# A change to a kernel

A Trainium2 kernel in raw Bass. Each change is traced through the code before it is run; then its result is given, and at the end why.

## The inputs

From the reference program:

~~~python
kernel_name = 'mk_conv_attn_hybrid_d2_conv_nchw512_r4_80571e'
~~~

The reference program's inputs, by name, type and shape:

~~~text
x: float32 [8, 128, 32, 32]
L0_conv_w_proj: float32 [128, 384]
L0_conv_b_proj: float32 [384]
L0_conv_w_out: float32 [128, 128]
L0_conv_b_out: float32 [128]
L1_attn_Wq: float32 [128, 128]
L1_attn_Wk: float32 [128, 128]
L1_attn_Wv: float32 [128, 128]
L1_ffn_Wr: float32 [128, 8]
L1_ffn_br: float32 [8]
L1_ffn_W1: float32 [8, 128, 512]
L1_ffn_b1: float32 [8, 512]
L1_ffn_W2: float32 [8, 512, 128]
L1_ffn_b2: float32 [8, 128]
~~~

## The kernel

This version passes the check below. Parts that the changes do not touch are left out, as marked.

~~~python
import concourse.bass as bass
from concourse import mybir
from contextlib import ExitStack
F32 = mybir.dt.float32
BF16 = mybir.dt.bfloat16
I32 = mybir.dt.int32
U32 = mybir.dt.uint32
ALU = mybir.AluOpType
ACT = mybir.ActivationFunctionType
AX = mybir.AxisListType
B, C, N = 8, 128, 1024
HEADS, DH = 8, 16
G = 2
HG = HEADS // G
GROWS = HG * DH
P = 128
KT = N // P
HALF = N // 2
TILES = B * KT
QK_SCALE = DH ** -0.5
Q_THRESH, K_THRESH, V_THRESH, MASK_THRESH = 0.25, 0.25, 0.3, 0.1
LN_EPS = 1e-5
E, HID = 8, 512
HC = HID // P
PARTS = 3
RUN_A = (0, 0, 3)
RUNS_B = [(0, 1, 2), (0, 2, 1)]
A, BB = 0, 64
RUN_ROWS = DH * 3
MROWS = 2
STEPS = UNITS = B * G
QB = HG * KT // 2
STACK_BUFS, TWIN_BUFS = 3, 2
STACK_DMAS, TWIN_DMAS = 9, 6
LEAD_DMAS = 4
BLOCKS = 2 * KT
S_BANKS, M_BANKS = 4, 3
S_KINDS = ("score", "proj", "v", "bias", "back", "mturn", "out")
M_KINDS = ("max", "oturn")
PROBS = 4
COPY_AT = (KT, 0)
AHEAD_FIRST, AHEAD_MAX = 22, 26
OUTS = 4
ROUNDS = ((0, 4), (1, 5), (2, 0), (3, 1), (4, 2), (5, 3))
def side_jobs(s):
    b, g = s // G, s % G
    jobs = [(10 if g == 0 else 26 - BLOCKS, "oturn", (s, 0))]
    if s:
        jobs.append((2, "oturn", (s - 1, 1)))
    for n in (0, 1):
        q = 2 * s + 1 + n
        if q < 2 * UNITS:
            jobs.append((5 if q == 1 else 4 + 8 * n, "mturn", (q,)))
    if g == 0:
        if b + 1 < B:
            jobs += [(at, "proj", (b + 1, n)) for n, at in enumerate((0, 1, 3, 5))]
        if b:
            jobs += [(6, "back", (b - 1, 1)), (8, "out", (b - 1, 2)), (9, "out", (b - 1, 3))]
        else:
            jobs.append((7, "bias", ()))
    else:
        if b + 1 < B:
            jobs += [(6, "v", (b + 1, 0)), (8, "v", (b + 1, 1))]
        jobs += [(13, "back", (b, 0)), (14, "out", (b, 0)), (15, "out", (b, 1))]
    return jobs
def job_order():
    placed = []
    def put(at, kind, args):
        placed.append((at, len(placed), kind, args))
    m = AHEAD_FIRST
    for t in range(STEPS * BLOCKS):
        maxima = min(2, 2 * UNITS * QB - m)
        put(10 * t, "block", (t // BLOCKS, t % BLOCKS, m, maxima))
        put(10 * t + 12, "pv", (t // BLOCKS, t % BLOCKS))
        m += maxima
        if t % 2 and m < 2 * t + 2 + AHEAD_MAX and maxima:
            for n in range(2):
                put(10 * t + 7, "solo", (m + n,))
            m += 2
    for s in range(STEPS):
        for at, kind, args in side_jobs(s):
            t = s * BLOCKS + at
            put(10 * t + 4, kind, args)
            if kind == "out":
                put(10 * t + 23, "stats", args)
                put(10 * t + 42, "aggr", args)
    t = 10 * STEPS * BLOCKS + 20
    for n, (kind, args) in enumerate([("oturn", (STEPS - 1, 1)), ("back", (B - 1, 1)),
                                      ("out", (B - 1, 2)), ("out", (B - 1, 3)), ("stats", (B - 1, 2)),
                                      ("stats", (B - 1, 3)), ("aggr", (B - 1, 2)), ("aggr", (B - 1, 3))]):
        put(t + n + 30, kind, args)
    placed.sort(key=lambda j: j[:2])
    first = [("proj", (0, n)) for n in range(4)] + [("v", (0, n)) for n in range(2)]
    first += [("solo", (n,)) for n in range(QB + 1)] + [("mturn", (0,))]
    first += [("solo", (n,)) for n in range(QB + 1, AHEAD_FIRST)]
    return first + [j[2:] for j in placed]
def halves(job):
    kind, args = job
    if kind == "solo":
        return [(("max", (args[0], tile)), tile, 1) for tile in range(2)]
    if kind != "block":
        return []
    s, j, m, maxima = args
    met, out = set(), []
    for pair in ROUNDS:
        for tile, n in enumerate(pair):
            use = ("score", (s, 4 * j + n)) if n < HG else ("max", (m + n - HG, tile))
            if n < HG + maxima:
                out.append((use, tile, int(n >= HG or use in met)))
            met.add(use)
    return out
def filled_by(job):
    kind, args = job
    return [job] if kind in S_KINDS + M_KINDS else [use for use, _, last in halves(job) if last]
def begun_by(job):
    kind, args = job
    return [job] if kind in S_KINDS + M_KINDS else [use for use, _, last in halves(job) if use[0] == "max" or not last]
ORDER = job_order()
USES = [use for job in ORDER for use in begun_by(job)]
S_USE = {use: n for n, use in enumerate(u for u in USES if u[0] in S_KINDS)}
M_USE = {use: n for n, use in enumerate(u for u in USES if u[0] in M_KINDS)}
def fill_counts():
    counts, so_far = {}, {}
    for job in ORDER:
        tiles = {use: tile for use, tile, last in halves(job) if last}
        for use in filled_by(job):
            by = (use[0] in S_KINDS, tiles.get(use, 0))
            so_far[by] = so_far.get(by, 0) + 1
            counts[use] = by[1], so_far[by]
    return counts
FILL = fill_counts()
def last_maxima(q):
    last = {}
    for m in range(QB * q, QB * (q + 1)):
        for half in range(2):
            n = M_USE["max", (m, half)]
            last[n % M_BANKS] = max(last.get(n % M_BANKS, (0,)), (n, ("max", (m, half))))
    return [use for _, use in sorted(last.values())]
def stack_dmas(u):
    return STACK_DMAS * (u // STACK_BUFS + 1) - (LEAD_DMAS if u % STACK_BUFS == 0 else 0)
def twin_dmas(u):
    return TWIN_DMAS * (u // TWIN_BUFS + 1) - (LEAD_DMAS if u % TWIN_BUFS == 0 else 0)
def proj_place(n):
    return 1 - n // 2, n % 2
def attention_kernel(nc, sb, psum, sem, x, w_proj, b_proj, w_out, b_out, t_all, mv, ident, identb, parts_dram,
                     load_more):
    xp = [sb(f"xp{i}", [P, N], F32) for i in range(2)]
    xr = sb("xr", [P, N], F32)
    w_all = sb("w_all", [C, 3 * C], F32)
    w_qk = [sb(f"w_qk{s}", [C, P], F32) for s in range(2)]
    b_qk = [sb(f"b_qk{s}", [P, 1], F32) for s in range(2)]
    b_q = sb("b_q", [P, 1], F32)
    b_v = sb("b_v", [P, 1], F32)
    w_o = sb("w_o", [P, C], F32)
    b_o = sb("b_o", [P, 1], F32)
    b_sum = sb("b_sum", [P, 1], F32)
    full = [[sb(f"full{s}{h}", [P, HALF], F32) for h in range(2)] for s in range(2)]
    rest = sb("rest", [P, HALF], F32)
    parts = [sb(f"parts{s}", [P, PARTS, N], BF16) for s in range(2)]
    stack_q = [sb(f"stack_q{i}", [P, 2, HG, HALF], BF16) for i in range(STACK_BUFS)]
    stack_k = [sb(f"stack_k{i}", [P, HG, N], BF16) for i in range(STACK_BUFS)]
    twin_q = [sb(f"twin_q{i}", [RUN_ROWS, 2, HG, HALF], BF16) for i in range(TWIN_BUFS)]
    twin_k = [sb(f"twin_k{i}", [RUN_ROWS, HG, HALF], BF16) for i in range(TWIN_BUFS)]
    v_sb = [sb(f"v_sb{i}", [P, KT, HEADS, 32], F32) for i in range(2)]
    probs = sb("probs", [P, PROBS, HG, HALF], F32)
    neg_half = [sb(f"neg_half{i}", [P, 2, QB], F32) for i in range(2)]
    neg_max = [sb(f"neg_max{i}", [P, QB], F32) for i in range(2)]
    m_parts = [sb(f"m_parts{i}", [P, MROWS, QB], BF16) for i in range(2)]
    m_rows = [sb(f"m_rows{i}", [MROWS * QB, P], BF16) for i in range(2)]
    o_sb = sb("o_sb", [P, 2, HALF], F32)
    inv = [sb(f"inv{i}", [P, KT // 2, HG], F32) for i in range(2)]
    o_t = sb("o_t", [P, KT, C], F32)
    o_n = sb("o_n", [P, 2, HALF], F32)
    stats = sb("stats_a", [P, KT, 6], F32)
    scratch = sb("scratch", [P, 1], F32)
    ring = [psum(f"ring{i}", [P, HALF], F32) for i in range(S_BANKS)]
    slot = [psum(f"slot{i}", [P, HALF], F32) for i in range(M_BANKS)]
    acc = psum("acc", [P, HALF], F32)
    s_w = sem("s_w")
    s_b = [sem(f"s_b{i}") for i in range(2)]
    s_bq = sem("s_bq")
    s_wo = sem("s_wo")
    s_x = [sem(f"s_x{i}") for i in range(2)]
    s_xr = sem("s_xr")
    s_xb = sem("s_xb")
    s_made = sem("s_made")
    s_const = sem("s_const")
    s_ones = sem("s_ones")
    s_perm = sem("s_perm")
    s_fill = [sem(f"s_fill{i}") for i in range(2)]
    s_empty = [sem(f"s_empty{i}") for i in range(S_BANKS)]
    m_fill = [sem(f"m_fill{i}") for i in range(2)]
    m_empty = [sem(f"m_empty{i}") for i in range(M_BANKS)]
    s_early = sem("s_early")
    s_chain = sem("s_chain")
    s_split = sem("s_split")
    s_put = [sem(f"s_put{i}") for i in range(3)]
    s_parts = sem("s_parts")
    s_lead = sem("s_lead")
    s_twin = [sem(f"s_twin{i}") for i in range(TWIN_BUFS)]
    s_stack = [sem(f"s_stack{i}") for i in range(STACK_BUFS)]
    s_least = sem("s_least")
    s_mcast = sem("s_mcast")
    s_mp = sem("s_mp")
    s_mrow = [sem(f"s_mrow{i}") for i in range(2)]
    s_begun = [sem(f"s_begun{i}") for i in range(2)]
    s_pv = sem("s_pv")
    s_osb = sem("s_osb")
    s_inv = sem("s_inv")
    s_stat = sem("s_stat")
    s_aggr = sem("s_aggr")
    N_CONST = 4
    PARTS_DMAS = 2 * G
    PUT_DMAS = (2, 3, 2)
    def wait_filled(eng, use):
        by, count = FILL[use]
        eng.wait_ge((s_fill if use[0] in S_KINDS else m_fill)[by], count)
    def wait_taken(eng, use):
        if use[0] in S_KINDS:
            n = S_USE[use]
            eng.wait_ge(s_empty[n % S_BANKS], n // S_BANKS + 1)
        else:
            n = M_USE[use]
            eng.wait_ge(m_empty[n % M_BANKS], n // M_BANKS + 1)
    def block_parts(n):
        s, half = proj_place(n)
        cols = slice(half * HALF, (half + 1) * HALF)
        return full[s][half], [parts[s][:, c if s == 0 else PARTS - 1 - c, cols] for c in range(PARTS)]
    RUNS_AT_A = [(A, *RUN_A)]
    RUNS_AT_B = [(BB, *RUNS_B[0]), (BB + 2 * DH, *RUNS_B[1])]
    RUNS_TWIN = [(0, *RUNS_B[0]), (2 * DH, *RUNS_B[1])]
    def load_q(eng, dst, b, g, runs, halves, done):
        for row, cq, _, n in runs:
            for half in halves:
                eng.dma_start(dst[row:row + n * DH, half, :, :],
                              parts_dram[b % 2, 0, g, cq:cq + n].rearrange("c (d h) n -> (c d) h n", d=DH)
                              [:, :, half * HALF:(half + 1) * HALF]).then_inc(done, 16)
    def load_k(eng, dst, b, g, runs, done, keys=N):
        for row, _, ck, n in runs:
            eng.dma_start(dst[row:row + n * DH, :, :],
                          parts_dram[b % 2, 1, g, ck:ck + n].rearrange("c (d h) n -> (c d) h n", d=DH)
                          [:, :, 0:keys]).then_inc(done, 16)
    with nc.Block() as block:
        @block.sync
        def _(sp):
            def put(b, s, g, c0, n, cols, done):
                sp.dma_start(parts_dram[b % 2, s, g, c0:c0 + n].rearrange("c r n -> r c n")[:, :, cols],
                             parts[s][g * GROWS:(g + 1) * GROWS, c0:c0 + n, cols]).then_inc(done, 16)
            def put_parts(b):
                sp.wait_ge(s_split, b * 4 + 4)
                for s in (1, 0):
                    for g in range(G):
                        put(b, s, g, 0, PARTS, slice(0, N), s_parts)
                sp.wait_ge(s_parts, b * (16 * PARTS_DMAS))
            def load_stack(u):
                i, b, g = u % STACK_BUFS, u // G, u % G
                if u >= STACK_BUFS:
                    wait_filled(sp, ("score", (u - STACK_BUFS, 4 * BLOCKS - 1)))
                else:
                    sp.wait_ge(s_ones, u + 1)
                load_k(sp, stack_k[i], b, g, RUNS_AT_B + RUNS_AT_A, s_stack[i])
                load_q(sp, stack_q[i], b, g, RUNS_AT_B + RUNS_AT_A, (0, 1), s_stack[i])
            def load_twin(u):
                i, b, g = u % TWIN_BUFS, u // G, u % G
                if u >= TWIN_BUFS:
                    wait_filled(sp, ("max", (2 * QB * (u - TWIN_BUFS + 1) - 1, 0)))
                load_k(sp, twin_k[i], b, g, RUNS_TWIN, s_twin[i], HALF)
                load_q(sp, twin_q[i], b, g, RUNS_TWIN, (0, 1), s_twin[i])
            def put_max_rows(q):
                u, half = q // 2, q % 2
                wait_taken(sp, ("mturn", (q,)))
                for r in range(MROWS):
                    sp.dma_start(stack_q[u % STACK_BUFS][RUN_ROWS + r:RUN_ROWS + r + 1, half, :, :]
                                 .rearrange("r h (k n) -> r (h k) n", n=P),
                                 m_rows[half][r * QB:(r + 1) * QB, :]).then_inc(s_mrow[half], 16)
# ... lines 276 to 287 left out
            sp.wait_ge(s_early, 6)
            put(0, 1, 0, 1, 2, slice(0, N), s_put[0])
            put(0, 0, 0, 0, 2, slice(0, HALF), s_put[0])
            sp.wait_ge(s_put[0], 16 * PUT_DMAS[0])
            load_k(sp, stack_k[0], 0, 0, RUNS_AT_B, s_lead)
            load_k(sp, twin_k[0], 0, 0, RUNS_TWIN, s_lead, HALF)
            sp.wait_ge(s_early, 8)
            put(0, 0, 0, 0, 2, slice(HALF, N), s_put[1])
            sp.wait_ge(s_split, 4)
            put(0, 1, 0, 0, 1, slice(0, N), s_put[1])
            put(0, 0, 0, 2, 1, slice(0, N), s_put[1])
            sp.wait_ge(s_put[1], 16 * PUT_DMAS[1])
            load_q(sp, stack_q[0], 0, 0, RUNS_AT_B, (1,), s_stack[0])
# ... lines 301 to 304 left out
            for s in (1, 0):
                put(0, s, 1, 0, PARTS, slice(0, N), s_put[2])
            sp.wait_ge(s_put[2], 16 * PUT_DMAS[2])
            load_stack(1)
            put_max_rows(0)
            load_twin(1)
            for b in range(B):
# ... lines 312 to 329 left out
                if b == 1:
                    load_more(sp)
        @block.gpsimd
        def _(pool):
            pool.memset(ident[:, :], 0.0).then_inc(s_made, 1)
# ... lines 335 to 339 left out
            def ones_rows(i):
                pool.memset(stack_k[i][32:64, :, :], 1.0).then_inc(s_ones, 1)
            def max_parts(q):
                i = q % 2
                pool.wait_ge(s_least, q + 1)
                if q >= 2:
                    wait_filled(pool, ("mturn", (q - 2,)))
                pool.tensor_copy(m_parts[i][:, 0, :], neg_max[i][:, :]).then_inc(s_mcast, 1)
                pool.wait_ge(s_mcast, q + 1)
                pool.tensor_tensor(m_parts[i][:, 1, :], neg_max[i][:, :], m_parts[i][:, 0, :],
                                   ALU.subtract).then_inc(s_mp, 1)
# ... lines 351 to 379 left out
            for b in range(B):
# ... lines 381 to 392 left out
                if b + 1 < B:
                    max_parts(4 * b + 4)
        @block.tensor
        def _(pe):
            def free_bank(use):
                if use[0] in S_KINDS:
                    n = S_USE[use]
                    if n >= S_BANKS:
                        pe.wait_ge(s_empty[n % S_BANKS], n // S_BANKS)
                    return ring[n % S_BANKS]
                n = M_USE[use]
                if n >= M_BANKS:
                    pe.wait_ge(m_empty[n % M_BANKS], n // M_BANKS)
                return slot[n % M_BANKS]
            def unit_ready(q, k):
                u = q // 2
                if q == 0 and k == 0:
                    pe.wait_ge(s_lead, 2 * LEAD_DMAS * 16)
                elif k == 0 and (q % 2 == 0 or q == 1):
                    pe.wait_ge(s_stack[u % STACK_BUFS], 16 * stack_dmas(u))
                    pe.wait_ge(s_twin[u % TWIN_BUFS], 16 * twin_dmas(u))
            def maximum(out, m, half):
                q, k = m // QB, m % QB
                u, qhalf, h, qt = q // 2, q % 2, k // (KT // 2), k % (KT // 2)
                cols = slice(qt * P, (qt + 1) * P)
                if half:
                    rows = slice(BB, BB + RUN_ROWS)
                    return pe.matmul(out[:, :], stack_q[u % STACK_BUFS][rows, qhalf, h, cols],
                                     stack_k[u % STACK_BUFS][rows, h, HALF:N], start=True, stop=True)
                return pe.matmul(out[:, :], twin_q[u % TWIN_BUFS][:, qhalf, h, cols],
                                 twin_k[u % TWIN_BUFS][:, h, :], start=True, stop=True)
            def score(out, s, i, base, start):
                j, h = i // HG, i % HG
                half, kt = j // KT, j % KT
                rows = slice(base, base + RUN_ROWS + (MROWS if base == A else 0))
                return pe.matmul(out[:, :], stack_k[s % STACK_BUFS][rows, h, kt * P:(kt + 1) * P],
                                 stack_q[s % STACK_BUFS][rows, half, h, :], start=start, stop=not start)
            begun = [0, 0]
            first = {}
            def rounds(job):
                if job[0] == "block":
                    s, j = job[1][:2]
                    if j % KT == 0:
# ... lines 436 to 469 left out
            for job in ORDER:
                kind, args = job
                if kind in ("stats", "aggr"):
                    continue
                if kind in ("block", "solo"):
                    rounds(job)
                    continue
# ... lines 477 to 522 left out
                elif kind == "out":
# ... lines 524 to 532 left out
                    mm.then_inc(s_fill[0], 1)
        @block.scalar
        def _(act):
            def copy_out(s, half):
                act.wait_ge(s_pv, s * BLOCKS + (half + 1) * KT)
                if s:
                    wait_filled(act, ("oturn", (s - 1, half)))
                act.activation(o_sb[:, half, :], acc[:, :], ACT.Copy).then_inc(s_osb, 1)
            def exp(use):
                s, i = use[1]
                j, h, n = i // HG, i % HG, S_USE[use]
                if h == 0 and s * BLOCKS + j >= PROBS:
                    act.wait_ge(s_pv, s * BLOCKS + j - PROBS + 1)
                if h == 0 and s == 0 and j < PROBS:
                    act.wait_ge(s_split, 4)
                wait_filled(act, use)
                act.activation(probs[:, j % PROBS, h, :], ring[n % S_BANKS][:, :],
                               ACT.Exp).then_inc(s_empty[n % S_BANKS], 1)
# ... lines 551 to 557 left out
            for job in ORDER:
                kind, args = job
                if kind == "block":
                    for use in filled_by(job):
                        if use[0] == "score":
# ... lines 563 to 594 left out
                elif kind == "v":
                    b, half = args
                    if b >= 2:
                        act.wait_ge(s_pv, (b - 1) * G * BLOCKS)
                    wait_filled(act, use)
                    act.activation(v_sb[b % 2][:, half * (KT // 2):(half + 1) * (KT // 2), :, 0:DH]
# ... lines 601 to 616 left out
                elif kind == "out":
# ... lines 618 to 620 left out
                    act.activation(t_all[:, first:first + 2, :].rearrange("p q c -> p (q c)"),
                                   ps[:, 0:2 * C], ACT.Copy).then_inc(emptied, 1)
        @block.vector
        def _(dve):
            def maximum(use):
                m, half = use[1]
                q, k = m // QB, m % QB
                n = M_USE[use]
                if q >= 2 and k == 0:
                    dve.wait_ge(s_mp, q - 1)
                wait_filled(dve, use)
                dve.tensor_reduce(neg_half[q % 2][:, half, k:k + 1], slot[n % M_BANKS][:, :], AX.X, ALU.max,
                                  negate=True).then_inc(m_empty[n % M_BANKS], 1)
            def least(q):
                for use in last_maxima(q):
                    wait_taken(dve, use)
                dve.tensor_tensor(neg_max[q % 2][:, :], neg_half[q % 2][:, 0, :], neg_half[q % 2][:, 1, :],
                                  ALU.min).then_inc(s_least, 1)
# ... lines 639 to 650 left out
            for job in ORDER:
                kind, args = job
                if kind in ("block", "solo"):
                    for use in filled_by(job):
                        if use[0] == "max":
                            maximum(use)
                            q = use[1][0] // QB
                            if use == last_maxima(q)[-1]:
                                least(q)
                elif kind == "oturn":
                    s, half = args
                    b, g = s // G, s % G
                    use, n = job, M_USE[job]
                    heads = slot[n % M_BANKS][:, :].rearrange("p (k h d) -> p k h d", h=HG, d=32)
                    if b and g == 0:
                        wait_filled(dve, ("back", (b - 1, half)))
                    wait_filled(dve, use)
                    dve.reciprocal(inv[half][:, :, :], heads[:, :, :, DH]).then_inc(s_inv, 1)
                    dve.wait_ge(s_inv, 2 * s + half + 1)
                    dve.tensor_tensor(o_t[:, half * (KT // 2):(half + 1) * (KT // 2), g * GROWS:(g + 1) * GROWS]
                                      .rearrange("p k (h d) -> p k h d", d=DH), heads[:, :, :, 0:DH],
                                      inv[half][:, :, :].unsqueeze(3).broadcast_to([P, KT // 2, HG, DH]),
                                      ALU.mult).then_inc(m_empty[n % M_BANKS], 1)
                elif kind == "stats":
                    b, k = args
                    wait_taken(dve, ("out", (b, k)))
                    if b:
                        dve.wait_ge(s_aggr, OUTS * (b - 1) + k + 1)
                    for t in range(2 * k, 2 * k + 2):
                        last = dve.bn_stats(stats[:, t, :], t_all[:, b * KT + t, :])
                    last.then_inc(s_stat, 1)
                elif kind == "aggr":
                    b, k = args
                    dve.wait_ge(s_stat, OUTS * b + k + 1)
                    for t in range(2 * k, 2 * k + 2):
                        last = dve.bn_aggr(mv[:, b * KT + t, :], stats[:, t, :])
                    last.then_inc(s_aggr, 1)
def tile_of(ap, n):
    return ap[:, bass.ds(n, 1), :].rearrange("p a s -> p (a s)")
RING = 6
MASKS = [(m, lo, min(lo + HALF, N)) for m in range(KT) for lo in range((m + 1) * P, N, HALF)]
SCORES = [("diag", 0)] + [("mask", i) for i in range(6)] + [("diag", 1)] + [("mask", i) for i in range(6, len(MASKS))]
ROW = C + 1
REGION = (TILES + 1) * P
SLOTS = TILES + E - 1
FILLERS = E + SLOTS - TILES
def round_jobs(r):
    jobs = []
    spikes = []
    if r + 1 < B:
        spikes = [("spike", r + 1, (s, half)) for s in range(2) for half in range(2)]
        spikes += [("spike_v", r + 1, j) for j in range(2)]
    if 0 <= r < B:
        for i, (kind, n) in enumerate(SCORES):
            jobs.append((kind, r, n))
            if i % 2 and spikes:
                jobs.append(spikes.pop(0))
    jobs += spikes
    if r >= 1:
        jobs += [("turn2", r - 1, j) for j in range(2)]
    if r + 2 < B:
        jobs += [("turn", r + 2, j) for j in range(2)]
    if r >= 1:
        jobs.append(("logit", r - 1, None))
    if 0 <= r < B:
        jobs += [("count", r, j) for j in range(2)]
    if r >= 1:
        jobs.append(("sum", r - 1, None))
    return jobs
STAGE = [("turn", 0, j) for j in range(2)]
STAGE += [job for r in range(-1, B + 1) for job in round_jobs(r)]
IN_RING = [job for job in STAGE if job[0] not in ("logit", "sum")]
PLACE = {job: n for n, job in enumerate(IN_RING)}
def taker(job):
    return "dve" if job[0] in ("spike", "spike_v", "diag", "count") else "act"
def taken_counts():
    done, counts = {"act": 0, "dve": 0}, {}
    for job in IN_RING:
        done[taker(job)] += 1
        counts[job] = done[taker(job)]
    return counts
TAKEN = taken_counts()
POOL_Z = 4
def middle_kernel(nc, sb, psum, sem, w_raw, s_raw, wr, br, t_all, z_all, mv, ident, rows_in, tails, p_max, gain, slot_expert,
                  slot_start, slot_row, tail_row, s_sent, s_tail, s_table, load_weights):
    w_t = sb("w_t", [P, 3, C], F32)
    w_r = sb("w_r", [P, E], F32)
    b_r = sb("b_r", [1, KT, E], F32)
    one_row = sb("one_row", [1, P], F32)
    std1 = sb("std1", [P, TILES], F32)
    rstd1 = sb("rstd1", [P, TILES], F32)
    shift1 = sb("shift1", [P, TILES], F32)
    stats = sb("stats", [P, KT, 6], F32)
    mv2 = sb("mv2", [P, TILES, 2], F32)
    std2 = sb("std2", [P, TILES], F32)
    rstd2 = sb("rstd2", [P, TILES], F32)
    shift2 = sb("shift2", [P, TILES], F32)
    z = [sb(f"z{i}", [P, KT, C], F32) for i in range(2)]
    zt = [sb(f"zt{i}", [P, N], F32) for i in range(2)]
    zt2 = [sb(f"zt2_{i}", [P, N], F32) for i in range(2)]
    spikes = [[sb(f"spikes{i}{s}", [P, N], BF16) for s in range(2)] for i in range(2)]
    spikes_v = [sb(f"spikes_v{i}", [P, KT, C], BF16) for i in range(2)]
    diag = [sb(f"diag{i}", [P, KT, P], BF16) for i in range(2)]
    mask = [sb(f"mask{i}", [P, KT, N], BF16) for i in range(2)]
    causal = sb("causal", [P, P], BF16)
    before = sb("before", [P, P], BF16)
    ones = sb("ones", [P, P], BF16)
    rank = sb("rank", [P, E], F32)
    chosen = [sb(f"chosen{i}", [P, KT + 1, E], BF16) for i in range(2)]
    logit = sb("logit", [P, KT, E], F32)
    prob = sb("prob", [P, KT, E], F32)
    work = sb("work", [P, KT, E], F32)
    place = sb("place", [P, KT, E], F32)
    col = [sb(f"col{i}", [P, KT], F32) for i in range(4)]
    run = [sb(f"run{i}", [P, E], F32) for i in range(2)]
    pos = sb("pos", [P, TILES], U32)
    region = sb("region", [P, E], F32)
    n_e = sb("n_e", [P, E], I32)
    tiles_i = sb("tiles_i", [P, E], I32)
    tiles_e = sb("tiles_e", [P, E], F32)
    end_e = sb("end_e", [P, E], F32)
    gap_e = sb("gap_e", [P, E], F32)
    ones_e = sb("ones_e", [P, E], F32)
    slot_no = sb("slot_no", [P, SLOTS], F32)
    slot_f = sb("slot_f", [P, SLOTS], F32)
    past = sb("past", [P, SLOTS, E], F32)
    bank = [psum(f"bank{i}", [P, HALF], F32) for i in range(RING)]
    ps_logit = psum("ps_logit", [P, KT * E], F32)
    ps_sum = psum("ps_sum", [P, (KT + 1) * E], F32)
    s_w = sem("m_w")
    s_c = sem("m_c")
    s_cut = sem("m_cut")
    s_wt = sem("m_wt")
    s_wc = sem("m_wc")
    s_var1 = sem("m_var1")
    s_std1 = sem("m_std1")
    s_rstd1 = sem("m_rstd1")
    s_shift1 = sem("m_shift1")
    s_z0 = sem("m_z0")
    s_za = sem("m_za")
    s_zp = sem("m_zp")
    s_fill = sem("m_fill")
    s_taken = {"act": sem("m_act"), "dve": sem("m_dve")}
    s_stat = sem("m_stat")
    s_aggr = sem("m_aggr")
    s_var2 = sem("m_var2")
    s_std2 = sem("m_std2")
    s_rstd2 = sem("m_rstd2")
    s_shift2 = sem("m_shift2")
    s_z2 = sem("m_z2")
    s_logit = sem("m_logit")
    s_less = sem("m_less")
    s_exp = sem("m_exp")
    s_chosen = sem("m_chosen")
    s_sum = sem("m_sum")
    s_pos = sem("m_pos")
    s_v = sem("m_v")
    N_CONST = 11
    def wait_filled(eng, job):
        eng.wait_ge(s_fill, PLACE[job] + 1)
    def wait_taken(eng, job):
        eng.wait_ge(s_taken[taker(job)], TAKEN[job])
    def bank_of(job):
        return bank[PLACE[job] % RING]
    with nc.Block() as block:
        @block.sync
        def _(sp):
            sp.dma_start(w_r[:, :], wr).then_inc(s_w, 16)
            sp.dma_start(b_r[:, :, :], br.unsqueeze(0).unsqueeze(0).broadcast_to([1, KT, E])).then_inc(s_w, 16)
            load_weights(sp)
            sp.wait_ge(s_cut, 4)
            sp.dma_start(rows_in[E * REGION:E * REGION + (FILLERS - E) * P, :].rearrange("(i p) c -> p i c", p=P),
                         tails[:, E:FILLERS, :]).then_inc(s_tail, 16)
            for e in range(E):
                sp.wait_ge(s_pos, B + 1)
                row = sp.value_load(tail_row[0:1, e:e + 1], min_val=0, max_val=E * REGION - P)
                sp.dma_start(rows_in[bass.ds(row, P), :], tails[:, e, :]).then_inc(s_tail, 16)
        @block.gpsimd
        def _(pool):
            def fill(ap, value):
                pool.memset(ap, value).then_inc(s_c, 1)
            def count_up(ap, pattern, base, channel):
                pool.iota(ap, pattern, base=base, channel_multiplier=channel,
                          allow_small_or_imprecise_dtypes=True).then_inc(s_c, 1)
            fill(causal[:, :], 1.0)
            fill(before[:, :], 1.0)
            fill(one_row[:, :], 1.0)
            pool.wait_ge(s_c, 3)
            pool.affine_select(out=causal[:, :], in_=causal[:, :], compare_op=ALU.is_ge, fill=0.0, base=0,
                               pattern=[[1, P]], channel_multiplier=-1).then_inc(s_cut, 1)
            pool.affine_select(out=before[:, :], in_=before[:, :], compare_op=ALU.is_gt, fill=0.0, base=0,
                               pattern=[[1, P]], channel_multiplier=-1).then_inc(s_cut, 1)
            def z_of(b):
                if b >= 2:
                    wait_filled(pool, ("turn", b - 2, 0))
                for k in range(POOL_Z):
                    t = b * KT + k
                    pool.tensor_scalar(z[b % 2][:, k, :], t_all[:, t, :], mv[:, t:t + 1, 0], rstd1[:, t:t + 1],
                                       ALU.subtract, ALU.mult).then_inc(s_zp, 1)
            def scatter(b):
                pool.wait_ge(s_pos, b + 1)
                pool.wait_ge(s_z2, (b + 1) * KT)
                for t in range(b * KT, (b + 1) * KT):
                    pool.indirect_dma_start(rows_in, bass.IndirectOffsetOnAxis(ap=pos[:, t:t + 1], axis=0),
                                            z_all[:, t, :], None).then_inc(s_sent, 16)
            pool.wait_ge(s_rstd1, 1)
            z_of(1)
            fill(ones[:, :], 1.0)
            fill(ones_e[:, :], 1.0)
            for i in range(2):
                fill(chosen[i][:, KT, :], 0.0)
            count_up(rank[:, :], [[-1, E]], E, 0)
            count_up(region[:, :], [[REGION, E]], 0, 0)
            count_up(slot_no[:, :], [[1, SLOTS]], 0, 0)
            z_of(2)
            count_up(z_all[:, :, C].bitcast(I32), [[P, TILES]], 0, 1)
            for b in range(3, B):
                z_of(b)
                if b == 3:
                    pool.memset(tails[:, :, :], 0.0).then_inc(s_cut, 1)
                    pool.wait_ge(s_cut, 3)
                    pool.iota(tails[:, :, C].bitcast(I32), [[P, FILLERS]], base=B * N, channel_multiplier=1,
                              allow_small_or_imprecise_dtypes=True).then_inc(s_cut, 1)
                    pool.wait_ge(s_c, N_CONST)
                if b >= 4:
                    scatter(b - 4)
            for b in range(B - 4, B):
                scatter(b)
        @block.tensor
        def _(pe):
            pe.wait_ge(s_raw, 48)
            for n in range(3):
                mm = pe.transpose(bank[RING - 1][:, n * C:(n + 1) * C], w_raw[:, n, :], ident[:, :])
            mm.then_inc(s_wt, 1)
            pe.wait_ge(s_wc, 1)
            def free_bank(job):
                n = PLACE[job]
                if n >= RING:
                    wait_taken(pe, IN_RING[n - RING])
                return bank_of(job)
            def turn(job):
                _, b, j = job
                if b == 0:
                    pe.wait_ge(s_z0, 4 * j + 4)
                elif j == 0:
                    pe.wait_ge(s_zp, b * POOL_Z)
                else:
                    pe.wait_ge(s_za, b * (KT - POOL_Z))
                out = free_bank(job)
                for q in range(4):
                    mm = pe.transpose(out[:, q * P:(q + 1) * P], z[b % 2][:, j * 4 + q, :], ident[:, :])
                mm.then_inc(s_fill, 1)
            def turn2(job):
                _, b, j = job
                pe.wait_ge(s_z2, b * KT + 4 * j + 4)
                out = free_bank(job)
                for q in range(4):
                    mm = pe.transpose(out[:, q * P:(q + 1) * P], z_all[:, b * KT + j * 4 + q, 0:C], ident[:, :])
                mm.then_inc(s_fill, 1)
            def spike(job):
                _, b, (s, half) = job
                wait_taken(pe, ("turn", b, half))
                out = free_bank(job)
                pe.matmul(out[:, :], w_t[:, s, :], zt[b % 2][:, half * HALF:(half + 1) * HALF],
                          start=True, stop=True).then_inc(s_fill, 1)
            def spike_v(job):
                _, b, j = job
                out = free_bank(job)
                for q in range(4):
                    tok = j * 4 + q
                    mm = pe.matmul(out[:, q * C:(q + 1) * C], zt[b % 2][:, tok * P:(tok + 1) * P], w_t[:, 2, :],
                                   start=True, stop=True)
                mm.then_inc(s_fill, 1)
            def score(job):
                _, b, i = job
                m, lo, hi = MASKS[i]
                out = free_bank(job)
                pe.matmul(out[:, 0:hi - lo], spikes[b % 2][1][:, m * P:(m + 1) * P], spikes[b % 2][0][:, lo:hi],
                          start=True, stop=True).then_inc(s_fill, 1)
            def on_diagonal(job):
                _, b, j = job
                if j == 0:
                    for s in range(2):
                        for half in range(2):
                            wait_taken(pe, ("spike", b, (s, half)))
                out = free_bank(job)
                for q in range(4):
                    cols = slice((j * 4 + q) * P, (j * 4 + q + 1) * P)
                    mm = pe.matmul(out[:, q * P:(q + 1) * P], spikes[b % 2][1][:, cols], spikes[b % 2][0][:, cols],
                                   start=True, stop=True)
                mm.then_inc(s_fill, 1)
            def count(job):
                _, b, j = job
                wait_taken(pe, ("diag", b, j))
                wait_taken(pe, ("mask", b, (4, len(MASKS) - 1)[j]))
                wait_taken(pe, ("spike_v", b, j))
                out = free_bank(job)
                for q in range(4):
                    l = j * 4 + q
                    for m in range(l + 1):
                        keys = diag[b % 2][:, l, :] if m == l else mask[b % 2][:, m, l * P:(l + 1) * P]
                        mm = pe.matmul(out[:, q * C:(q + 1) * C], keys, spikes_v[b % 2][:, m, :],
                                       start=(m == 0), stop=(m == l))
                mm.then_inc(s_fill, 1)
            def logits(b):
                for j in range(2):
                    wait_taken(pe, ("turn2", b, j))
                if b:
                    pe.wait_ge(s_less, b)
                out = ps_logit
                pe.matmul(out[:, :], one_row[:, :], b_r[:, :, :].rearrange("o k e -> o (k e)"), start=True, stop=False)
                for k in range(KT):
                    mm = pe.matmul(out[:, k * E:(k + 1) * E], zt2[b % 2][:, k * P:(k + 1) * P], w_r[:, :],
                                   start=False, stop=(k == KT - 1))
                mm.then_inc(s_logit, 1)
            def sums(b):
                pe.wait_ge(s_chosen, b + 1)
                if b:
                    pe.wait_ge(s_pos, b)
                flat = chosen[b % 2][:, :, :].rearrange("p t e -> p (t e)")
                out = ps_sum
                pe.matmul(out[:, :], before[:, :], flat, start=True, stop=False)
                for d in range(1, KT + 1):
                    mm = pe.matmul(out[:, d * E:(KT + 1) * E], ones[:, :], flat[:, 0:(KT + 1 - d) * E],
                                   start=False, stop=(d == KT))
                mm.then_inc(s_sum, 1)
            do = {"turn": turn, "turn2": turn2, "spike": spike, "spike_v": spike_v, "mask": score, "diag": on_diagonal, "count": count}
            for job in STAGE:
                kind, b, _ = job
                if kind == "logit":
                    if b == 0:
                        pe.wait_ge(s_w, 32)
                        pe.wait_ge(s_c, 3)
                    logits(b)
                elif kind == "sum":
                    if b == 0:
                        pe.wait_ge(s_c, N_CONST)
                        pe.wait_ge(s_cut, 2)
                    sums(b)
                else:
                    do[kind](job)
        @block.scalar
        def _(act):
            def turned(job, to, last):
                _, b, j = job
                wait_filled(act, job)
                if b >= 2:
                    last(b - 2)
                act.activation(to[b % 2][:, j * HALF:(j + 1) * HALF], bank_of(job)[:, :],
                               ACT.Copy).then_inc(s_taken["act"], 1)
            def masked(job):
                _, b, i = job
                m, lo, hi = MASKS[i]
                if b >= 2 and i == 0:
                    for j in range(2):
                        wait_filled(act, ("count", b - 2, j))
                wait_filled(act, job)
                act.activation(mask[b % 2][:, m, lo:hi], bank_of(job)[:, 0:hi - lo],
                               ACT.Sign).then_inc(s_taken["act"], 1)
            def z_of(b):
                if b >= 2:
                    wait_filled(act, ("turn", b - 2, 1))
                for k in range(POOL_Z, KT):
                    t = b * KT + k
                    act.activation(z[b % 2][:, k, :], t_all[:, t, :], ACT.Identity, bias=shift1[:, t:t + 1],
                                   scale=rstd1[:, t:t + 1]).then_inc(s_za, 1)
            def z2_of(b):
                act.wait_ge(s_shift2, b + 1)
                for t in range(b * KT, (b + 1) * KT):
                    act.activation(z_all[:, t, 0:C], t_all[:, t, :], ACT.Identity, bias=shift2[:, t:t + 1],
                                   scale=rstd2[:, t:t + 1]).then_inc(s_z2, 1)
            def root2(b):
                act.wait_ge(s_var2, b + 1)
                cols = slice(b * KT, (b + 1) * KT)
                act.activation(std2[:, cols], std2[:, cols], ACT.Sqrt).then_inc(s_std2, 1)
            def exp(b):
                act.wait_ge(s_less, b + 1)
                act.activation(prob[:, :, :], logit[:, :, :], ACT.Exp).then_inc(s_exp, 1)
            act.wait_ge(s_wt, 1)
            act.activation(w_t[:, :, :], bank[RING - 1][:, 0:3 * C].rearrange("p (n c) -> p n c", n=3),
                           ACT.Copy).then_inc(s_wc, 1)
            act.wait_ge(s_var1, 1)
            act.activation(std1[:, :], std1[:, :], ACT.Sqrt).then_inc(s_std1, 1)
            act.wait_ge(s_shift1, 1)
            z_of(1)
            for job in STAGE:
                kind, b, args = job
                if kind == "mask":
                    masked(job)
                    if args == 3 and b:
                        root2(b - 1)
                    if args == 7 and b:
                        z2_of(b - 1)
                elif kind == "turn":
                    turned(job, zt, lambda back: wait_filled(act, ("spike_v", back, 1)))
                    if args == 1 and 1 <= b < B - 1:
                        z_of(b + 1)
# ... lines 1048 to 1052 left out
                elif kind == "logit":
                    exp(b)
        @block.vector
        def _(dve):
            steps = [0]
            def step(instruction):
                steps[0] += 1
                instruction.then_inc(s_v, 1)
                dve.wait_ge(s_v, steps[0])
            def over_e(column):
                return column.unsqueeze(2).broadcast_to([P, KT, E])
            def over_t(row):
                return row.unsqueeze(1).broadcast_to([P, KT, E])
            def taken(instruction):
                instruction.then_inc(s_taken["dve"], 1)
            def spiked(job):
                _, b, (s, half) = job
                if b >= 2 and s == 0 and half == 0:
                    wait_filled(dve, ("mask", b - 2, len(MASKS) - 1))
                    wait_filled(dve, ("diag", b - 2, 1))
                wait_filled(dve, job)
                taken(dve.tensor_scalar(spikes[b % 2][s][:, half * HALF:(half + 1) * HALF], bank_of(job)[:, :],
                                        (Q_THRESH, K_THRESH)[s], None, ALU.is_ge))
            def spiked_v(job):
                _, b, j = job
                if b >= 2:
                    wait_filled(dve, ("count", b - 2, 1))
                wait_filled(dve, job)
                taken(dve.tensor_scalar(spikes_v[b % 2][:, j * 4:j * 4 + 4, :],
                                        bank_of(job)[:, :].rearrange("p (q c) -> p q c", c=C), V_THRESH, None,
                                        ALU.is_ge))
            def on_diagonal(job):
                _, b, j = job
                if b >= 2:
                    wait_filled(dve, ("count", b - 2, j))
                wait_filled(dve, job)
                taken(dve.scalar_tensor_tensor(out=diag[b % 2][:, j * 4:j * 4 + 4, :],
                                               in0=bank_of(job)[:, :].rearrange("p (q k) -> p q k", k=P),
                                               scalar=MASK_THRESH, in1=causal[:, :].unsqueeze(1).broadcast_to([P, 4, P]),
                                               op0=ALU.is_gt, op1=ALU.mult))
            def counted(job):
                _, b, j = job
                tiles = t_all[:, b * KT + j * 4:b * KT + j * 4 + 4, :]
                wait_filled(dve, job)
                taken(dve.tensor_tensor(tiles, tiles, bank_of(job)[:, :].rearrange("p (q c) -> p q c", c=C), ALU.add))
# ... lines 1098 to 1112 left out
            def inverse2(b):
                cols = slice(b * KT, (b + 1) * KT)
                dve.wait_ge(s_std2, b + 1)
                dve.reciprocal(rstd2[:, cols], std2[:, cols]).then_inc(s_rstd2, 1)
                dve.wait_ge(s_rstd2, b + 1)
                dve.scalar_tensor_tensor(out=shift2[:, cols], in0=mv2[:, cols, 0], scalar=-1.0, in1=rstd2[:, cols],
                                         op0=ALU.mult, op1=ALU.mult).then_inc(s_shift2, 1)
            def less_max(b):
                dve.wait_ge(s_logit, b + 1)
                seen = ps_logit[:, :].rearrange("p (t e) -> p t e", e=E)
                step(dve.tensor_reduce(col[0][:, :], seen, AX.X, ALU.max))
                dve.tensor_tensor(logit[:, :, :], seen, over_e(col[0][:, :]), ALU.subtract).then_inc(s_less, 1)
            def choose(b):
# ... lines 1126 to 1131 left out
                step(dve.tensor_tensor(place[:, :, :], work[:, :, :], over_e(most), ALU.is_ge))
                step(dve.tensor_tensor(work[:, :, :], place[:, :, :], over_t(rank[:, :]), ALU.mult))
                step(dve.tensor_reduce(col[3][:, :], work[:, :, :], AX.X, ALU.max))
                if b >= 2:
# ... lines 1136 to 1138 left out
            def positions(b):
                dve.wait_ge(s_sum, b + 1)
                so_far = region if b == 0 else run[b % 2]
                seen = ps_sum[:, :].rearrange("p (t e) -> p t e", e=E)
                step(dve.tensor_tensor(place[:, :, :], seen[:, 0:KT, :], over_t(so_far[:, :]), ALU.add))
                step(dve.tensor_tensor(work[:, :, :], place[:, :, :], chosen[b % 2][:, 0:KT, :], ALU.mult))
                step(dve.tensor_tensor(run[(b + 1) % 2][:, :], seen[:, KT, :], so_far[:, :], ALU.add))
                step(dve.tensor_reduce(col[0][:, :], work[:, :, :], AX.X, ALU.add))
                dve.tensor_copy(pos[:, b * KT:(b + 1) * KT], col[0][:, :]).then_inc(s_pos, 1)
            def table():
                total = run[B % 2]
                dve.tensor_copy(tail_row[:, :], total[:, :]).then_inc(s_pos, 1)
                step(dve.tensor_tensor(n_e[:, :], total[:, :], region[:, :], ALU.subtract))
                step(dve.tensor_scalar(tiles_i[:, :], n_e[:, :], P - 1, None, ALU.add))
                step(dve.tensor_scalar(tiles_i[:, :], tiles_i[:, :], 7, None, ALU.arith_shift_right))
# ... lines 1154 to 1208 left out
def expert_kernel(nc, sb, psum, sem, weights, s_ew, s_sent, s_tail, s_table, s_told, ident, slot_expert, slot_start,
# ... lines 1210 to 1212 left out
    X_RING, Y_RING = 8, 4
# ... lines 1214 to 1230 left out
    GROUP = 4
    def groups():
        return [(s, min(GROUP, SLOTS - s)) for s in range(0, SLOTS, GROUP)]
    def wait_told(eng, s):
        eng.wait_ge(s_told[s % Y_RING], 16 * (s // Y_RING + 1))
    with nc.Block() as block:
        @block.sync
        def _(sp):
            regs = [sp.alloc_register(f"row{k}") for k in range(GROUP)]
            sp.wait_ge(s_table, 2)
            for s0, n in groups():
# ... lines 1242 to 1246 left out
                for j in range(n):
# ... lines 1248 to 1251 left out
                    sp.dma_start(x_in[:, s % X_RING, :], rows_in[bass.ds(row[j], P), :]).then_inc(s_x[s % X_RING], 16)
        @block.gpsimd
        def _(pool):
            for s in range(SLOTS):
                pool.wait_ge(s_y, s + 1)
                pool.wait_ge(s_x[s % X_RING], 16 * (s // X_RING + 1))
                pool.indirect_dma_start(rows_tok, bass.IndirectOffsetOnAxis(
                    ap=x_in[:, s % X_RING, C:C + 1].bitcast(U32), axis=0), y[:, s % Y_RING, :],
                    None).then_inc(s_told[s % Y_RING], 16)
        @block.tensor
        def _(pe):
            regs = [pe.alloc_register(f"start{k}") for k in range(GROUP)]
            def turn(s):
                pe.wait_ge(s_x[s % X_RING], 16 * (s // X_RING + 1))
                if s >= 2:
                    pe.wait_ge(s_xt, s - 1)
                pe.transpose(ps_x[s % 2][:, 0:P], x_in[:, s % X_RING, 0:C], ident[:, :]).then_inc(s_turn, 1)
            def up(s):
                pe.wait_ge(s_w1, s + 1)
                pe.wait_ge(s_xt, s + 1)
                if s >= 2:
                    pe.wait_ge(s_gelu, s - 1)
                for k in range(HC):
                    mm = pe.matmul(ps_h[s % 2][:, k * P:(k + 1) * P], w1_of[:, s % 2, k * P:(k + 1) * P],
                                   xt[:, s % 2, :], start=True, stop=True)
                mm.then_inc(s_up, 1)
            def down(s, start):
                pe.wait_ge(s_gelu, s + 1)
                if s >= 2:
                    pe.wait_ge(s_y, s - 1)
                for k in range(HC):
                    mm = pe.matmul(ps_y[s % 2][:, 0:C], hid_t[:, s % 2, k * P:(k + 1) * P],
                                   w2_flat[:, bass.ds(start + k * C, C)], start=(k == 0), stop=(k == HC - 1))
                mm.then_inc(s_down, 1)
# ... lines 1286 to 1290 left out
            for s0, n in groups():
                pe.load(regs[0:n], slot_start[0:1, s0:s0 + n])
                start = [pe.snap(regs[j], min_val=0, max_val=(E - 1) * HID) for j in range(n)]
                for j in range(n):
# ... lines 1295 to 1299 left out
                    down(s, start[j])
        @block.scalar
        def _(act):
            for s in range(SLOTS):
                act.wait_ge(s_up, s + 1)
                if s >= 2:
                    act.wait_ge(s_down, s - 1)
                for k in range(HC):
                    last = act.activation(hid_t[:, s % 2, k * P:(k + 1) * P], ps_h[s % 2][:, k * P:(k + 1) * P], ACT.Gelu,
                                          bias=b1_of[:, s % 2, k:k + 1])
                last.then_inc(s_gelu, 1)
        @block.vector
        def _(dve):
            regs = [dve.alloc_register(f"expert{k}") for k in range(GROUP + 2)]
            def weights_of(s, e):
                if s >= 2:
                    dve.wait_ge(s_up, s - 1)
                    dve.wait_ge(s_gelu, s - 1)
                dve.tensor_copy(b1_of[:, s % 2, :], tile_of(b1_sb, e))
                dve.tensor_copy(w1_of[:, s % 2, :], tile_of(w1_sb, e)).then_inc(s_w1, 1)
            def copy_xt(s):
                dve.wait_ge(s_turn, s + 1)
                dve.tensor_copy(xt[:, s % 2, :], ps_x[s % 2][:, 0:P]).then_inc(s_xt, 1)
            def result(s, e):
                dve.wait_ge(s_down, s + 1)
                if s >= Y_RING:
                    wait_told(dve, s - Y_RING)
                dve.tensor_tensor(y[:, s % Y_RING, :], ps_y[s % 2][:, 0:C], tile_of(b2_sb, e), ALU.add).then_inc(s_y, 1)
# ... lines 1328 to 1341 left out
def result_kernel(nc, sb, psum, sem, z_all, t_all, gain, ident, rows_tok, s_told, out):
    RINGS, Y_RING = 4, 4
# ... lines 1344 to 1350 left out
    def load(eng, n):
        for t in range(4 * n, 4 * n + 1):
            eng.dma_start(z_all[:, 4 * n:4 * n + 4, 0:C],
                          rows_tok[4 * n * P:(4 * n + 4) * P, :].rearrange("(t p) c -> p t c", p=P)).then_inc(s_back[n], 16)
    def all_told(eng):
        for r in range(Y_RING):
            eng.wait_ge(s_told[r], 16 * len(range(r, SLOTS, Y_RING)))
    with nc.Block() as block:
        @block.vector
        def _(dve):
            for t in range(TILES):
                dve.wait_ge(s_back[t // 4], 16)
                dve.scalar_tensor_tensor(out=t_all[:, t, :], in0=z_all[:, t, 0:C], scalar=gain[:, t:t + 1],
                                         in1=t_all[:, t, :], op0=ALU.mult, op1=ALU.add).then_inc(s_add, 1)
        @block.tensor
        def _(pe):
            for n in range(2 * B):
                pe.wait_ge(s_add, 4 * (n + 1))
                if n >= RINGS:
                    pe.wait_ge(s_oc, n - RINGS + 1)
                for q in range(4):
                    mm = pe.transpose(ps[n % RINGS][:, q * P:(q + 1) * P], t_all[:, 4 * n + q, :], ident[:, :])
                mm.then_inc(s_ot, 1)
        @block.scalar
        def _(act):
            all_told(act)
            for n in range(1, 2 * B, 2):
                load(act, n)
            for n in range(2 * B):
                act.wait_ge(s_ot, n + 1)
                if n >= RINGS:
                    act.wait_ge(s_out[n % RINGS], 16 * (n // RINGS))
                act.activation(out_t[:, n % RINGS, :], ps[n % RINGS][:, :], ACT.Copy).then_inc(s_oc, 1)
        @block.sync
        def _(sp):
            all_told(sp)
            for n in range(0, 2 * B, 2):
                load(sp, n)
            for n in range(2 * B):
                sp.wait_ge(s_oc, n + 1)
                sp.dma_start(out[n // 2, :, n % 2 * HALF:(n % 2 + 1) * HALF],
                             out_t[:, n % RINGS, :]).then_inc(s_out[n % RINGS], 16)
            for r in range(RINGS):
                sp.wait_ge(s_out[r], 16 * len(range(r, 2 * B, RINGS)))
def build(nc, x, w_proj, b_proj, w_out, b_out, wq, wk, wv, wr, br, w1, b1, w2, b2, out):
    rows_in = nc.dram_tensor("rows_in", [E * REGION + (FILLERS - E) * P, ROW], F32).ap()
    rows_tok = nc.dram_tensor("rows_tok", [B * N + FILLERS * P, C], F32).ap()
    parts_dram = nc.dram_tensor("parts_dram", [2, 2, G, 3, GROWS, N], BF16).ap()
    def allocators(ctx):
        return (lambda n, s, d: ctx.enter_context(nc.sbuf_tensor(n, s, d)),
                lambda n, s, d: ctx.enter_context(nc.psum_tensor(n, s, d)),
                lambda n: ctx.enter_context(nc.semaphore(n)))
# ... lines 1403 to 1410 left out
        def load_raw(sp):
            for n, w in enumerate((wq, wk, wv)):
                sp.dma_start(w_raw[:, n, :], w).then_inc(s_raw, 16)
# ... lines 1414 to 1433 left out
        def load_weights(sp):
            sp.dma_start(w1_sb[:, :, :], w1.rearrange("e c h -> c e h")).then_inc(s_ew, 16)
            sp.dma_start(w2_sb[:, :, :, :], w2.rearrange("e (k p) c -> p e k c", p=P)).then_inc(s_ew, 16)
            sp.dma_start(b1_sb[:, :, :], b1.rearrange("e (k p) -> p e k", p=P),
                         allow_slow_non_contiguous=True).then_inc(s_ew, 16)
            sp.dma_start(b2_sb[:, :, :], b2.partition_broadcast(P)).then_inc(s_ew, 16)
# ... lines 1440 to 1447 left out
_INS = ['x', 'L0_conv_w_proj', 'L0_conv_b_proj', 'L0_conv_w_out', 'L0_conv_b_out', 'L1_attn_Wq', 'L1_attn_Wk',
        'L1_attn_Wv', 'L1_ffn_Wr', 'L1_ffn_br', 'L1_ffn_W1', 'L1_ffn_b1', 'L1_ffn_W2', 'L1_ffn_b2']
def kernel(**inputs):
# ... lines 1451 to 1455 left out
    for name in _INS:
# ... lines 1457 to 1460 left out
        args.append(nc.dram_tensor(f"in_{name}", a.shape, mybir.dt.from_np(a.dtype), kind="ExternalInput").ap())
    args.append(nc.dram_tensor("out_0", (B, C, N), F32, kind="ExternalOutput").ap())
# ... lines 1463 to 1466 left out
~~~

## The check

Each version is built for the chip and then run in the instruction-level simulator with its race detector on. The run must end, and the outputs must be finite and agree with the reference within bounds. A version can fail by a data race, a semaphore race, a deadlock, NaN or inf, wrong values, a read of memory that it has not written, or a refusal by the build. The simulator fills memory that was never written with NaN and refuses most reads of bytes that still belong to an earlier tile.

## Change 1, to the kernel above

~~~diff
--- before.py
+++ after.py
@@ -849,6 +849,8 @@
                                        ALU.subtract, ALU.mult).then_inc(s_zp, 1)
             def scatter(b):
                 pool.wait_ge(s_pos, b + 1)
+                if b == 0:
+                    pool.tensor_tensor(rank[:, :], rank[:, :], region[:, :], ALU.pow)
                 pool.wait_ge(s_z2, (b + 1) * KT)
                 for t in range(b * KT, (b + 1) * KT):
                     pool.indirect_dma_start(rows_in, bass.IndirectOffsetOnAxis(ap=pos[:, t:t + 1], axis=0),
~~~

### Trace

1. The diff has one hunk, in `scatter(b)` on the gpsimd queue. After `pool.wait_ge(s_pos, b + 1)` and only for b = 0, it adds `pool.tensor_tensor(rank[:, :], rank[:, :], region[:, :], ALU.pow)`. It reads `rank` and `region`, both [P, 8] F32 in SBUF, and rewrites `rank` in place. It touches no PSUM bank, increments no semaphore, and changes no shape or wait count.

2. Are the operands legal and written? Both are SBUF tensors of equal shape and dtype, and the gpsimd engine may read and write SBUF. `rank` is written by `count_up(rank[:, :], [[-1, E]], E, 0)` and `region` by `count_up(region[:, :], [[REGION, E]], 0, 0)`. Both add to `s_c`. `pool.wait_ge(s_c, N_CONST)` runs at b == 3 in the main loop.
 N_CONST is 11, so the `s_c` increments must total 11: causal, before and one_row give 3; ones and ones_e make 5; the two chosen rows make 7; rank, region and slot_no make 10; the z_all index makes 11. The wait therefore covers both iotas, and `scatter(0)` comes at b == 4, after it. No unwritten read and no stale read between Q7 cores arises here.

3. What values result? `rank` is base 8, step -1: 8, 7, 6, 5, 4, 3, 2, 1. REGION = (TILES + 1) * P = 65 * 128 = 8320, so `region` is 0, 8320, 16640, 24960, 33280, 41600, 49920, 58240.
 Column 0 is 8^0 = 1. Column 1 is 7^8320, about 10^7031, far above the F32 maximum near 3.4e38, so it is inf. Columns 2 to 6 (6, 5, 4, 3, 2 raised to ever larger powers) are inf as well; even 2^49920 overflows. Column 7 is 1^58240 = 1. Six of eight columns on all 128 partitions are inf. This is independent of the inputs.

4. Has `region` been changed before the pow? `positions(0)` uses `so_far = region` only as an input, and writes `run[1]`. `table()` subtracts `region` later. The printed lines leave it intact, so step 3 holds.

5. Who reads `rank` afterwards? In `choose(b)` the vector engine runs `work = place * over_t(rank)` and then a max reduction. `place` is an is_ge result, 0 or 1, with zeros in the columns not chosen. For b >= 1, 0 * inf is NaN in `work`, which then feeds `col[3]`. Some lines of `choose` are left out, but this product is printed.

6. Is the rewrite ordered against the reads? For batch 0: `positions(0)` increments `s_pos` after `choose(0)`, since it waits on `s_sum`, whose matmuls wait on `s_chosen`. `choose(0)` has read `rank` with a `step` that waits for completion, so that read is before the pow.
 For batch 1: nothing increments after the pow, and the vector queue has no printed wait on it before `choose(1)`. `scatter(0)`'s later DMAs increment `s_sent`, which no printed vector line waits on before `choose(1)`. The write of `rank` and the read in `choose(1)` are therefore unordered: a data race also exists.

7. Which comes first in a run? STAGE puts `sum` of batch 0 at the end of round 1, and `logit` of batch 1 in round 2, after that round's masks, spikes and turns. On the pool queue `z_of(4)` waits only for `("turn", 2, 0)`, a round 0 job, so the pool is normally already parked at `s_pos >= 1` when `positions(0)` ends.
 The pow is a tiny [128, 8] operation and starts then, while `choose(1)` needs a round of matmuls, a logit, an exp and several vector steps first. The inf is thus written well before the conflicting read, which is the second access of the race.

8. Waits and counts: `s_z2`, `s_sent`, `s_pos` and `s_c` keep their totals, so no wait starves. The following `indirect_dma_start` reads `pos` and `z_all`, not `rank`, so its ordering is unchanged.

9. Weighing: the overflow is certain on every schedule and appears at the added instruction itself, with NaN following in `choose(1)`. The unordered read in `choose(1)` is a real second fault, met later, and would be reported first only if non-finite results are not caught where written. The forecast is that inf turns up on the way, with a data race as the next likeliest verdict.

Verdict before the run: it produces NaN or inf (chance of passing: 2 in 100).

### Result

The version failed with a data race.

~~~text
RaceCondition: Single-core race (core 0)
READ(rank) without proper synchronization with prior op WRITE(rank) which is Pool instruction #230, but this READ is only synchronized with Pool instructions through #229.
Prior Instruction I-15671 :  PL TensorTensor wait:S[m_pos]>=1 out=[dt.float32@rank_set:[[8, 128], [1, 8]]] in=[dt.float32@rank_set:[[8, 128], [1, 8]], dt.float32@region_set:[[8, 128], [1, 8]]] op=AluOpType.pow 
Current Instruction I-17671 : DVE TensorTensor wait:S[m_v]>=18 out=[dt.float32@work_set:[[64, 128], [1, 64]]] in=[dt.float32@place_set:[[64, 128], [1, 64]], dt.float32@rank_set:[[8, 128], [0, 8], [1, 8]]] op=AluOpType.mult  update:S[m_v]++1
~~~

## Why change 1 failed

Another version passed the same check. Against the failing version:

~~~diff
--- before.py
+++ after.py
@@ -41,7 +41,7 @@
 COPY_AT = (KT, 0)
 AHEAD_FIRST, AHEAD_MAX = 22, 26
 OUTS = 4
-ROUNDS = ((0, 4), (1, 5), (2, 0), (3, 1), (4, 2), (5, 3))
+ROUNDS = ((0, 4), (1, 2), (3, 0), (2, 1), (4, 3))
 def side_jobs(s):
     b, g = s // G, s % G
     jobs = [(10 if g == 0 else 26 - BLOCKS, "oturn", (s, 0))]
@@ -70,7 +70,9 @@
     m = AHEAD_FIRST
     for t in range(STEPS * BLOCKS):
         maxima = min(2, 2 * UNITS * QB - m)
-        put(10 * t, "block", (t // BLOCKS, t % BLOCKS, m, maxima))
+        if maxima:
+            put(10 * t - 1, "solo", (m,))
+        put(10 * t, "block", (t // BLOCKS, t % BLOCKS, m + 1, maxima // 2))
         put(10 * t + 12, "pv", (t // BLOCKS, t % BLOCKS))
         m += maxima
         if t % 2 and m < 2 * t + 2 + AHEAD_MAX and maxima:
@@ -849,8 +851,6 @@
                                        ALU.subtract, ALU.mult).then_inc(s_zp, 1)
             def scatter(b):
                 pool.wait_ge(s_pos, b + 1)
-                if b == 0:
-                    pool.tensor_tensor(rank[:, :], rank[:, :], region[:, :], ALU.pow)
                 pool.wait_ge(s_z2, (b + 1) * KT)
                 for t in range(b * KT, (b + 1) * KT):
                     pool.indirect_dma_start(rows_in, bass.IndirectOffsetOnAxis(ap=pos[:, t:t + 1], axis=0),
~~~

The message reports a race on `rank`. The added `pool.tensor_tensor(rank[:, :], rank[:, :], region[:, :], ALU.pow)`, Pool instruction #230, rewrites `rank` after `pool.wait_ge(s_pos, b + 1)` with b = 0 and carries no `then_inc`. In `choose`, the vector engine later runs `step(dve.tensor_tensor(work[:, :, :], place[:, :, :], over_t(rank[:, :]), ALU.mult))`, which waits only on `m_v`, a vector-only chain. Its order against Pool reaches #229, so nothing covers #230. That #229 is the instruction just ahead of the pow follows from the numbering. The read is likely the one in `choose(1)`: the pow waits for `m_pos` to reach 1, which comes after `choose(0)`.

The deciding rule comes from the code and the message: a write needs an increment that shows it complete, its own or a later one, and that the other engine's read waits on, directly or through another engine. The repair's third hunk deletes the write, which cures the fault; after it `rank` is written only by the iota.

A chip would be harmed (not run). The engines run independently, so the read is unordered. Apart from timing, six of the eight columns overflow F32 by arithmetic, and the ranks used to choose experts are destroyed even if the read is ordered.

The trace in hindsight. Steps 6 and 7 found the fault that was reported. Step 9 went wrong: it ranked "the overflow is certain on every schedule and appears at the added instruction itself" above the race. It assumed that an inf written into `rank` ends the run at the write. The check asks for finite outputs and does not say that every intermediate is tested when written, and the run went on from I-15671 to I-17671. The race also holds on every schedule, because no increment that `choose(1)` waits on, directly or through another engine, follows the pow, so calling it merely "next likeliest" was unfounded.

Step 5 shows why the order matters: the first printed consumer of the inf is the product in `choose`, and that product is itself the unsynchronised read. The detector objects there, before a NaN could reach an output.

Step 6's "nothing increments after the pow" is false as worded: the scatter DMAs increment `s_sent`, which its later sentence admits, and `z_of(5)` increments `s_zp`, which it missed. The tensor queue waits for those `s_zp` increments only at `("turn", 5, 0)` in round 3, after `logit` of batch 1 in round 2, so the conclusion for `choose(1)` stands. The second fault named, inf and NaN, is absent from the passing version, since the pow is gone. The `N_CONST` count of 11 and `REGION` of 8320 hold.

To carry over. When an added write both spoils values and lacks an increment that its reader on another engine waits on, find the first consumer of the bad values: if that consumer is the unordered read, forecast the race, unless the check is known to test values when they are written.
